# A change to a kernel

A Trainium2 kernel in Tile for eight cores. Each change is traced through the code before it is run; then its result is given, and at the end why.

## The inputs

From the reference program:

~~~python
kernel_name = 'mk_adj_resnorm_d1_adj_r2_33b9d9'
_drawn_inputs = setup_float32
def setup_float32(seed: int=0):
    np.random.seed(seed)
    _w = jnp.asarray
    def _rec_inputs():
        import jax
        import jax.numpy as jnp
        _gk = jax.random.key(0)
        x = -0.0001538 + 1 * jax.random.normal(jax.random.fold_in(_gk, 1), (16, 512, 384), jnp.float32)
        _a = jax.random.bernoulli(jax.random.fold_in(_gk, 2), 0.03125, (16, 512, 512))
        _a = jnp.logical_or(_a, jnp.swapaxes(_a, -1, -2))
        _a = jnp.logical_or(_a, jnp.eye(512, dtype=bool))
        _af = _a.astype(jnp.float32)
        _af = _af * jax.random.uniform(jax.random.fold_in(_gk, 3), (16, 512, 512), jnp.float32, 0.05, 4.42607)
        adj = _af
        return (x, adj)
    x, adj = _rec_inputs()
    def _L0_gnn_setup():
        import jax, jax.numpy as jnp
        import numpy as np
        NUM_HEADS = 12
        HIDDEN = 384
        HEAD = HIDDEN // NUM_HEADS
        SCALE = HIDDEN ** (-0.5)
        key = jax.random.key(0)
        ks = jax.random.split(key, 8)
        B, N = (16, 256)
        std = HIDDEN ** (-0.5)
        return {'x': jax.random.normal(ks[0], (B, N, HIDDEN), dtype=jnp.float32), 'encoding_bias': jax.random.normal(ks[1], (B, N, N), dtype=jnp.float32), 'Wq': jax.random.normal(ks[2], (HIDDEN, HIDDEN), dtype=jnp.float32) * std, 'Wk': jax.random.normal(ks[3], (HIDDEN, HIDDEN), dtype=jnp.float32) * std, 'Wv': jax.random.normal(ks[4], (HIDDEN, HIDDEN), dtype=jnp.float32) * std, 'bv': jax.random.normal(ks[5], (HIDDEN,), dtype=jnp.float32) * 0.01, 'Wo': jax.random.normal(ks[6], (HIDDEN, HIDDEN), dtype=jnp.float32) * std, 'bo': jax.random.normal(ks[7], (HIDDEN,), dtype=jnp.float32) * 0.01}
    _L0_gnn_all = _L0_gnn_setup()
    _L0_gnn_in = {k: v for k, v in _L0_gnn_all.items() if k in ('Wq', 'Wk', 'Wv', 'bv', 'Wo', 'bo')}
    del _L0_gnn_all
    return {'x': x, 'adj': adj, 'L0_gnn_Wq': _L0_gnn_in['Wq'], 'L0_gnn_Wk': _L0_gnn_in['Wk'], 'L0_gnn_Wv': _L0_gnn_in['Wv'], 'L0_gnn_bv': _L0_gnn_in['bv'], 'L0_gnn_Wo': _L0_gnn_in['Wo'], 'L0_gnn_bo': _L0_gnn_in['bo']}
def setup_float32(seed=0):
    import zlib
    import numpy as np
    out = dict(_drawn_inputs(seed))
    spreads = {}
    factors = {'L0_gnn_bv': 5.148, 'L0_gnn_bo': 5.682}
    for name, (base, spread) in spreads.items():
        noise = np.random.default_rng([zlib.crc32(name.encode()), seed]).standard_normal(out[name].shape)
        drawn = base * np.exp(spread * noise) if base else spread * noise
        out[name] = jnp.asarray(drawn.astype(out[name].dtype))
    for name, factor in factors.items():
        out[name] = (out[name] * factor).astype(out[name].dtype)
    return out
def setup_inputs():
    return {k: jnp.asarray(v).astype(jnp.bfloat16) for k, v in setup_float32(0).items()}
~~~

## The kernel

This version passes the check below.

~~~python
from concourse import mybir
import concourse.bass as bass
from concourse.masks import make_identity
F32 = mybir.dt.float32
BF = mybir.dt.bfloat16
AF = mybir.ActivationFunctionType
ALU = mybir.AluOpType
ET = mybir.EngineType
NB, N, C, H, D = 2, 512, 384, 12, 32
NT = N // 128
SCALE = float(C) ** -0.5
EPS = 1e-5
PBUFS = 20
DUE0, DT, D_M, D_PV, D_FIN, SLACK = 5907, 2170, 2221, 7427, 7184, 0
class Plan:
    HOP = 200
    def __init__(self, rings):
        self.rings, self.t, self.names = rings, {}, []
    def add(self, name, eng, fn, deps=(), alloc=None, n=1, frees=(), soft=(), kind=None, ready=0, lat=0, due=1e9):
        self.t[name] = dict(eng=eng, fn=fn, deps=list(deps), alloc=alloc, n=n, frees=list(frees), soft=list(soft), kind=kind, ready=ready, lat=lat, due=due)
        self.names.append(name)
    def order(self, slack=150):
        t = self.t
        succ = {k: [] for k in t}
        for k, v in t.items():
            for d in v["deps"] + v["soft"]:
                succ[d].append(k)
        prio = {}
        def due(k):
            if k not in prio:
                v = t[k]
                late = min((due(s) - self.HOP for s in succ[k]), default=1e9)
                prio[k] = min(v["due"], late) - min(v["eng"].values()) - v["lat"]
            return prio[k]
        for k in t:
            due(k)
        free, end, eng_of, kind = {}, {}, {}, None
        ring = {r: [] for r in self.rings}
        released = {}
        left, out = list(t), []
        while left:
            cand = []
            for k in left:
                v = t[k]
                if any(d not in end for d in v["deps"]):
                    continue
                rt = 0
                if v["alloc"]:
                    R = ring[v["alloc"]]
                    idx = len(R) + v["n"] - 1 - self.rings[v["alloc"]]
                    if idx >= 0:
                        if R[idx] not in released:
                            continue
                        rt = released[R[idx]]
                best = None
                for e, d in v["eng"].items():
                    s = max(free.get(e, 0), v["ready"], rt + self.HOP)
                    for p in v["deps"]:
                        s = max(s, end[p] + t[p]["lat"] + (60 if eng_of[p] == e else self.HOP))
                    if v["kind"] and kind and e == "PE" and v["kind"] != kind:
                        d += 110
                    if best is None or s + d < best[1] + best[2]:
                        best = (e, s, d)
                cand.append((best[1], prio[k], k, best))
            s0, _, _, b0 = min(cand)
            k, b = min((c for c in cand if c[3][0] == b0[0] and c[0] <= s0 + slack), key=lambda c: (c[1], c[0]))[2:]
            e, s, d = b
            v = t[k]
            end[k], eng_of[k], free[e] = s + d, e, s + d
            if v["kind"] and e == "PE":
                kind = v["kind"]
            if v["alloc"]:
                for i in range(v["n"]):
                    ring[v["alloc"]].append((k, i))
                if v["alloc"] == "M":
                    for q in succ[k]:
                        prio[q] = min(prio[q], s)
            for tile, who in [(f, w) for f, w in v["frees"]]:
                if all(w in end for w in who):
                    released[tile] = max(end[w] for w in who)
            left.remove(k)
            out.append((s, k, e))
        out.sort(key=lambda o: o[0])
        self.end = end
        return out
def input_shard_spec():
    return {}
def kernel(tc, ins, outs):
    nc = tc.nc
    x, adj, out = ins["x"], ins["adj"], outs[0]
    Wq, Wk, Wv, Wo = (ins["L0_gnn_" + n] for n in ("Wq", "Wk", "Wv", "Wo"))
    bv, bo = ins["L0_gnn_bv"], ins["L0_gnn_bo"]
    with (
        tc.sbuf_pool(name="cst", bufs=1) as cst,
        tc.sbuf_pool(name="pp", bufs=PBUFS) as ppool,
        tc.sbuf_pool(name="wk", bufs=3) as wk,
        tc.psum_pool(name="psS", bufs=3) as psS,
        tc.psum_pool(name="psM", bufs=2) as psM,
    ):
        x_sb = [cst.tile([128, NT, C], BF, name=f"x{b}") for b in range(NB)]
        xb_sb = [cst.tile([128, NT, C], BF, name=f"xb{b}") for b in range(NB)]
        a_sb = [cst.tile([128, NT, N], BF, name=f"a{b}") for b in range(NB)]
        wqk_sb = [cst.tile([128, 2, C], BF, name=f"wqk{g}") for g in range(3)]
        w_sb = {k: cst.tile([128, 3, C], BF, name=f"w{k}") for k in "vo"}
        xT = [cst.tile([128, 3, N], BF, name=f"xT{b}") for b in range(NB)]
        wqkT = [cst.tile([128, 2, 3, 128], BF, name=f"wqkT{g}") for g in range(3)]
        wvT = cst.tile([128, 3, C], BF, name="wvT")
        woT = cst.tile([128, 3, C], BF, name="woT")
        qT = [[cst.tile([128, N], BF, name=f"qT{b}{g}") for g in range(3)] for b in range(NB)]
        kT = [[cst.tile([128, N], BF, name=f"kT{b}{g}") for g in range(3)] for b in range(NB)]
        E = [[cst.tile([128, 2, NT, 128], BF, name=f"E{b}{i}") for i in range(2)] for b in range(NB)]
        V = [[cst.tile([128, H, D + 1], BF, name=f"V{b}{m}") for m in range(NT)] for b in range(NB)]
        osb = [[cst.tile([128, C], BF, name=f"o{b}{t}") for t in range(NT)] for b in range(NB)]
        CW = [C] * 7 + [C + 2]
        res = [cst.tile([128, CW[u]], BF, name=f"res{u}") for u in range(8)]
        recv = [cst.tile([128, 8, CW[u]], BF, name=f"recv{u}") for u in range(8)]
        rall = cst.tile([128, 24, 4], F32, name="rall")
        chk = cst.tile([128, 24, 4], F32, name="chk")
        cnt = cst.tile([128, 4], F32, name="cnt")
        amn = [cst.tile([128, NT * N // 2], BF, name=f"amn{b}") for b in range(NB)]
        esum = cst.tile([128, 4], F32, name="esum")
        flag = cst.tile([1, 1], mybir.dt.int32, name="flag")
        ones = cst.tile([128, 1], BF, name="ones")
        bvb = cst.tile([128, C], BF, name="bvb")
        bob = cst.tile([128, C], BF, name="bob")
        ident = cst.tile([128, 128], BF, name="ident")
        mhalf = cst.tile([128, 1], F32, name="mhalf")
        pid = nc.sync.partition_id()
        xs, as_ = x[bass.ds(pid * 2, 2)], adj[bass.ds(pid * 2, 2)]
        xr = lambda b, t0, t1: xs[b, t0 * 128 : t1 * 128].rearrange("(t p) c -> p t c", p=128)
        nc.sync.dma_start(out=x_sb[0][:, 0:2], in_=xr(0, 0, 2))
        nc.scalar.dma_start(out=wqk_sb[0][:, 0], in_=Wq[0:128])
        nc.scalar.dma_start(out=wqk_sb[0][:, 1], in_=Wk[0:128])
        nc.sync.dma_start(out=x_sb[0][:, 2:4], in_=xr(0, 2, 4))
        nc.sync.dma_start(out=a_sb[0][:], in_=as_[0].rearrange("(t p) c -> p t c", p=128))
        nc.sync.dma_start(out=w_sb["v"][:], in_=Wv.rearrange("(t p) c -> p t c", p=128))
        nc.sync.dma_start(out=bvb[:], in_=bv[None, :].to_broadcast([128, C]))
        for g in (1, 2):
            nc.sync.dma_start(out=wqk_sb[g][:, 0], in_=Wq[g * 128 : (g + 1) * 128])
            nc.sync.dma_start(out=wqk_sb[g][:, 1], in_=Wk[g * 128 : (g + 1) * 128])
        nc.sync.dma_start(out=x_sb[1][:], in_=xr(1, 0, 4))
        nc.sync.dma_start(out=bob[:], in_=bo[None, :].to_broadcast([128, C]))
        nc.sync.dma_start(out=a_sb[1][:], in_=as_[1].rearrange("(t p) c -> p t c", p=128))
        nc.sync.dma_start(out=w_sb["o"][:], in_=Wo.rearrange("(t p) c -> p t c", p=128))
        make_identity(nc, ident[:])
        for b in range(NB):
            for m in range(NT):
                nc.gpsimd.memset(V[b][m][:, :, D : D + 1], 1.0)
        nc.gpsimd.memset(mhalf[:], -0.5)
        nc.gpsimd.memset(ones[:], 1.0)
        nc.gpsimd.memset(res[7][:, C:], 0.0)
        nc.scalar.preload_act_table_set("exp_and_others")
        EV = {"DVE": nc.vector.tensor_copy, "ACT": lambda out, in_: nc.scalar.activation(out=out, in_=in_, func=AF.Copy), "POOL": nc.gpsimd.tensor_copy}
        ELT = {"DVE": nc.vector, "POOL": nc.gpsimd}
        T = {}
        plan = Plan({"S": 3, "M": 2, "P": PBUFS})
        add = plan.add
        def mtile(key, shape, dt):
            T[key] = psM.tile(shape, dt, name="m", tag="m")
            return T[key]
        def transposes(name, blocks, dst, deps, ready=0, a=None, early=False, ev_name=None):
            n = len(blocks)
            def pe(e):
                ps = mtile(name, [128, 1024], BF)
                for i, blk in enumerate(blocks):
                    nc.tensor.transpose(ps[:, i * 128 : (i + 1) * 128], blk, ident[:])
            def ev(e):
                s = T.pop(name)[:, : n * 128]
                EV[e](out=dst, in_=s if a is None else s.rearrange("p (a n) -> p a n", a=a))
            add(name, {"PE": 66 * n + 5}, pe, deps, alloc="M", kind="f", ready=ready)
            engs = {"DVE": 70 + int(0.52 * 128 * n), "ACT": 180 + int(0.7 * 128 * n)}
            add(name + ".e", engs, ev, [name], frees=[((name, 0), [name + ".e"])])
        def proj(b, g, i, early=False):
            dst = (qT, kT)[i][b][g]
            name = f"{'qk'[i]}{b}{g}"
            def pe(e):
                ps = mtile(name, [128, N], F32)
                for ct in range(3):
                    nc.tensor.matmul(ps[:], lhsT=wqkT[g][:, i, ct, :], rhs=xT[b][:, ct, :], start=(ct == 0), stop=(ct == 2))
            def ev(e):
                EV[e](out=dst[:], in_=T.pop(name)[:])
            add(name, {"PE": 790}, pe, [f"wqk{g}.e", f"xt{b}0.e", f"xt{b}1.e"], alloc="M", kind="f")
            engs = {"DVE": 600, "ACT": 480}
            add(name + ".e", engs, ev, [name], frees=[((name, 0), [name + ".e"])])
        def vproj(b, m):
            name = f"v{b}{m}"
            def pe(e):
                ps = mtile(name, [128, C], F32)
                for ct in range(3):
                    nc.tensor.matmul(ps[:], lhsT=xT[b][:, ct, m * 128 : (m + 1) * 128], rhs=wvT[:, ct, :], start=(ct == 0), stop=(ct == 2))
            def ev(e):
                nc.vector.tensor_tensor(
                    out=V[b][m][:, :, 0:D],
                    in0=T.pop(name)[:].rearrange("p (h d) -> p h d", h=H),
                    in1=bvb[:].rearrange("p (h d) -> p h d", h=H),
                    op=ALU.add,
                )
            add(name, {"PE": 595}, pe, ["wv0.e", "wv1.e", f"xt{b}{m // 2}.e"], alloc="M", kind="f")
            add(name + ".e", {"DVE": 470}, ev, [name], frees=[((name, 0), [name + ".e"])], ready=7300)
        def emake(b, i, ready):
            name = f"E{b}{i}"
            def pe(e):
                ps = mtile(name, [128, 1024], BF)
                for j in range(2):
                    for m in range(NT):
                        o0 = (j * NT + m) * 128
                        nc.tensor.transpose(ps[:, o0 : o0 + 128], a_sb[b][:, 2 * i + j, m * 128 : (m + 1) * 128], ident[:])
            def ev(e):
                nc.scalar.activation(out=E[b][i][:].rearrange("p a m n -> p (a m n)"), in_=T.pop(name)[:], func=AF.Exp, accum_out=esum[:, 2 * b + i : 2 * b + i + 1])
            add(name, {"PE": 560}, pe, [], alloc="M", kind="f", ready=ready)
            add(name + ".e", {"ACT": 1000}, ev, [name], frees=[((name, 0), [name + ".e"])])
        def xbadd(b, ready):
            def ew(e):
                ELT[e].tensor_tensor(out=xb_sb[b][:], in0=x_sb[b][:], in1=bob[:][:, None, :].to_broadcast([128, NT, C]), op=ALU.add)
            add(f"xb{b}", {"DVE": 870, "POOL": 3100}, ew, [], ready=ready)
        seq = [(b, t, g) for b in range(NB) for ts in (([0, 1], [2], [3]) if b == 0 else ([0], [1], [2], [3])) for g in range(3) for t in ts]
        NS = len(seq)
        slot = {s: k for k, s in enumerate(seq)}
        def attention(k):
            b, t, g = seq[k]
            def sc(e):
                S = [psS.tile([128, 2, NT, 128], F32, name="S", tag="S") for _ in range(2)]
                for m in range(NT):
                    for j in range(4):
                        r = slice(32 * j, 32 * j + 32)
                        nc.tensor.matmul(
                            S[j // 2][:, j % 2, m, :],
                            lhsT=kT[b][g][r, m * 128 : (m + 1) * 128],
                            rhs=qT[b][g][r, t * 128 : (t + 1) * 128],
                            start=True, stop=True, tile_position=(32 * j, 0),
                        )
                T["S", k] = S
            add(f"s{k}", {"PE": 270}, sc, [f"q{b}{g}.e", f"k{b}{g}.e"] + ([f"s{k - 1}"] if k else []), alloc="S", n=2, kind="r", due=DUE0 + DT * k)
            for s in range(2):
                def ex(e, s=s):
                    p = ppool.tile([128, 2, NT * 128], BF, name="p", tag="p")
                    nc.scalar.activation(out=p[:].rearrange("p a n -> p (a n)"), in_=T["S", k][s][:].rearrange("p a m n -> p (a m n)"), func=AF.Exp, scale=SCALE)
                    T["P", k, s] = p
                def mu(e, s=s):
                    p = T["P", k, s]
                    ELT[e].tensor_tensor(
                        out=p[:], in0=p[:],
                        in1=E[b][t // 2][:, t % 2].rearrange("p m n -> p (m n)")[:, None, :].to_broadcast([128, 2, NT * 128]),
                        op=ALU.mult,
                    )
                i = 2 * k + s
                add(f"x{i}", {"ACT": 905}, ex, [f"s{k}"] + ([f"x{i - 1}"] if i else []), alloc="P", due=DUE0 + DT * (k + 0.5 * s) + 1100, frees=[((f"s{k}", s), [f"x{i}"])])
                add(f"m{i}", {"POOL": 2080, "DVE": 605}, mu, [f"x{i}", f"E{b}{t // 2}.e"], due=DUE0 + DT * (k + 0.5 * s) + 1100 + D_M)
            def pv(e):
                O = mtile(("O", k), [128, 4, D + 1], F32)
                for j in range(4):
                    p = T["P", k, j // 2]
                    for m in range(NT):
                        nc.tensor.matmul(O[:, j, :], lhsT=p[:, j % 2, m * 128 : (m + 1) * 128], rhs=V[b][m][:, 4 * g + j, :], start=(m == 0), stop=(m == NT - 1))
            def recip(e):
                nc.vector.reciprocal(out=rall[:, k, :][:, :, None], in_=T["O", k][:, :, D : D + 1])
            def norm(e):
                nc.vector.tensor_tensor(
                    out=osb[b][t][:, g * 128 : (g + 1) * 128].rearrange("p (h d) -> p h d", h=4),
                    in0=T.pop(("O", k))[:, :, 0:D], in1=rall[:, k, :][:, :, None].to_broadcast([128, 4, D]), op=ALU.mult,
                )
            add(f"pv{k}", {"PE": 390}, pv, [f"m{2 * k}", f"m{2 * k + 1}"] + [f"v{b}{m}.e" for m in range(NT)],
                alloc="M", kind="f", frees=[((f"x{2 * k + s}", 0), [f"pv{k}"]) for s in range(2)], due=DUE0 + DT * (k + 0.5) + D_PV)
            add(f"r{k}", {"DVE": 90}, recip, [f"pv{k}"])
            add(f"n{k}", {"DVE": 205}, norm, [f"r{k}"], frees=[((f"pv{k}", 0), [f"n{k}"])])
        def finish(b, t):
            u = b * NT + t
            last = u == 2 * NT - 1
            ks = [slot[b, t, g] for g in range(3)]
            oT = cst.tile([128, 3, 128], BF, name=f"oT{u}")
            y_sb = cst.tile([128, C], F32, name=f"y{u}")
            rs = wk.tile([128, 1], F32, name="rs", tag=f"rs{u}")
            mv = wk.tile([128, 2], F32, name="mv", tag=f"mv{u}")
            ob = lambda g: osb[b][t][:, g * 128 : (g + 1) * 128]
            if last:
                transposes(f"oa{u}", [ob(0), ob(1)], oT[:, 0:2, :].rearrange("p a n -> p (a n)"), [f"n{ks[0]}", f"n{ks[1]}"])
                transposes(f"ob{u}", [ob(2)], oT[:, 2, :], [f"n{ks[2]}"])
            else:
                transposes(f"ob{u}", [ob(0), ob(1), ob(2)], oT[:].rearrange("p a n -> p (a n)"), [f"n{k}" for k in ks])
            def y1(e):
                y = mtile(("y", u), [128, C], F32)
                nc.tensor.matmul(y[:], lhsT=ident[:], rhs=xb_sb[b][:, t, :], start=True, stop=False)
                for ct in range(2):
                    nc.tensor.matmul(y[:], lhsT=oT[:, ct, :], rhs=woT[:, ct, :], start=False, stop=False)
                if not last:
                    y2(e)
            def y2(e):
                nc.tensor.matmul(T["y", u][:], lhsT=oT[:, 2, :], rhs=woT[:, 2, :], start=False, stop=True)
            wo = ["wo0.e", "wo1.e", f"xb{b}"]
            if last:
                add(f"y1{u}", {"PE": 600}, y1, [f"oa{u}.e"] + wo, alloc="M", kind="f")
                add(f"y{u}", {"PE": 200}, y2, [f"y1{u}", f"ob{u}.e"], kind="f")
                yt = f"y1{u}"
            else:
                add(f"y{u}", {"PE": 810}, y1, [f"ob{u}.e"] + wo, alloc="M", kind="f")
                yt = f"y{u}"
            st = wk.tile([128, 6], F32, name="st", tag=f"st{u}")
            def bn(e):
                nc.vector.bn_stats(out=st[:], in_=T["y", u][:])
            def ba(e):
                nc.vector.bn_aggr(out=mv[:], in_=st[:])
            def yc(e):
                EV[e](out=y_sb[:], in_=T["y", u][:])
            def rstd(e):
                nc.gpsimd.tensor_scalar(out=rs[:], in0=mv[:, 1:2], scalar1=EPS, scalar2=None, op0=ALU.add)
                nc.gpsimd.tensor_tensor(out=rs[:], in0=rs[:], in1=mhalf[:], op=ALU.pow)
            def apply(e):
                src = T["y", u] if last else y_sb
                ELT[e].tensor_scalar(out=res[u][:, 0:C], in0=src[:], scalar1=mv[:, 0:1], scalar2=rs[:], op0=ALU.subtract, op1=ALU.mult)
            def send(e):
                parts = [(slice(0, 64), u), (slice(64, 128), u + 1)] if last else [(slice(0, 128), u)]
                inc = [cc.remote_dma_broadcast_einops(recv[u][p], res[u][p], remote_sem=cc.sems[i], repeat="R p f -> S p R f") for p, i in parts]
                for n, (p, i) in zip(inc, parts):
                    cc.wait_inc(cc.sems[i], n, acquire=[recv[u][p]])
                    nc.sync.dma_start(out=out.rearrange("(r b) (t p) c -> b t p r c", b=NB, p=128)[b, t, p], in_=recv[u][p, :, 0:C])
            add(f"bn{u}", {"DVE": 470}, bn, [f"y{u}"], due=DUE0 + DT * ks[2] + D_FIN)
            add(f"ba{u}", {"DVE": 75}, ba, [f"bn{u}"])
            if last:
                add(f"rs{u}", {"POOL": 780}, rstd, [f"ba{u}"])
                add(f"ap{u}", {"DVE": 590}, apply, [f"rs{u}"], frees=[((yt, 0), [f"ap{u}"])])
            else:
                add(f"yc{u}", {"ACT": 380, "DVE": 470}, yc, [f"y{u}"], frees=[((yt, 0), [f"yc{u}", f"bn{u}"])])
                add(f"rs{u}", {"POOL": 780}, rstd, [f"ba{u}"])
                add(f"ap{u}", {"DVE": 400, "POOL": 1620}, apply, [f"rs{u}", f"yc{u}"])
            plan.t[f"bn{u}"]["frees"] = plan.t.get(f"yc{u}", plan.t[f"ap{u}"])["frees"]
            add(f"snd{u}", {"POOL": 50}, send, [f"ap{u}"], lat=540)
            add(f"dma{u}", {"DMA": 2200}, None, [f"snd{u}"], lat=1350)
            add(f"sto{u}", {"DMA": 2400}, None, [f"dma{u}"])
        def amin(b):
            def f(e):
                src, w = a_sb[b][:].rearrange("p t n -> p (t n)"), NT * N // 2
                ELT[e].tensor_tensor(out=amn[b][:, 0:w], in0=src[:, 0:w], in1=src[:, w : 2 * w], op=ALU.min)
                while w > 64:
                    w //= 2
                    ELT[e].tensor_tensor(out=amn[b][:, 0:w], in0=amn[b][:, 0:w], in1=amn[b][:, w : 2 * w], op=ALU.min)
            add(f"am{b}", {"DVE": 1450, "POOL": 4200}, f, [], ready=(6100, 11600)[b])
        def chain(name, deps, ops):
            for i, (f, d) in enumerate(ops):
                add(f"{name}{i}", {"DVE": d}, f, [f"{name}{i - 1}"] if i else deps)
            return f"{name}{len(ops) - 1}"
        def in_range(k0, k1, count):
            r, ck = (z[:, k0:k1, :].rearrange("p k h -> p (k h)") for z in (rall, chk))
            V_, d = nc.vector, 70 + 4 * (k1 - k0)
            return [
                (lambda e: V_.tensor_scalar(out=ck, in0=r, scalar1=1.0 / N - 2e-6, scalar2=None, op0=ALU.is_lt), d),
                (lambda e: V_.scalar_tensor_tensor(out=ck, in0=r, scalar=1.0 / N + 2e-6, in1=ck, op0=ALU.is_gt, op1=ALU.add), d),
                (lambda e: V_.scalar_tensor_tensor(out=ck, in0=r, scalar=1e-30, in1=ck, op0=ALU.is_ge, op1=ALU.mult), d),
                (lambda e: V_.scalar_tensor_tensor(out=ck, in0=r, scalar=1e5, in1=ck, op0=ALU.is_le, op1=ALU.mult, accum_out=count), d + 70),
            ]
        def checks():
            V_, X = nc.vector, mybir.AxisListType.X
            c = lambda i: cnt[:, i : i + 1]
            e_ok = chain("ck", ["am0", "am1"] + [f"E{b}{i}.e" for b in range(NB) for i in range(2)], [
                (lambda e: V_.tensor_tensor(out=amn[0][:, 64:128], in0=amn[0][:, 0:64], in1=amn[1][:, 0:64], op=ALU.min), 100),
                (lambda e: V_.tensor_reduce(out=c(2), in_=amn[0][:, 64:128], axis=X, op=ALU.min), 130),
                (lambda e: V_.tensor_reduce(out=c(3), in_=esum[:], axis=X, op=ALU.add), 70),
                (lambda e: V_.tensor_scalar(out=c(3), in0=c(3), scalar1=1e25, scalar2=None, op0=ALU.is_le), 70),
                (lambda e: V_.scalar_tensor_tensor(out=c(2), in0=c(2), scalar=-57.0, in1=c(3), op0=ALU.is_ge, op1=ALU.mult), 70),
            ])
            early = chain("cl", [e_ok] + [f"n{k}" for k in range(NS - 1)], in_range(0, NS - 1, c(0)) + [(lambda e: V_.tensor_tensor(out=c(0), in0=c(0), in1=c(2), op=ALU.mult), 70)])
            return chain("cz", [early, f"n{NS - 1}"], in_range(NS - 1, NS, c(1)) + [
                (lambda e: V_.tensor_scalar(out=res[7][:, C : C + 1], in0=c(1), scalar1=c(0), scalar2=95.5, op0=ALU.add, op1=ALU.is_lt), 80),
            ])
        def warm(e):
            ps = mtile("warm", [128, 512], F32)
            for i in range(6):
                nc.tensor.matmul(ps[:], lhsT=wz[:, 0:128], rhs=wz[:], start=True, stop=True)
        wz = cst.tile([128, 512], BF, name="wz")
        nc.vector.memset(wz[:], 0.0)
        xblk = lambda b, h: [x_sb[b][:, t, ct * 128 : (ct + 1) * 128] for ct in range(3) for t in (2 * h, 2 * h + 1)]
        for h, rdy in ((0, 3900), (1, 4500)):
            transposes(f"xt0{h}", xblk(0, h), xT[0][:, :, h * 256 : h * 256 + 256], [], rdy, a=3, early=True)
        wblk = lambda g: [wqk_sb[g][:, k, ct * 128 : (ct + 1) * 128] for k in range(2) for ct in range(3)]
        for g, rdy in ((0, 3100), (1, 7900), (2, 8500)):
            transposes(f"wqk{g}", wblk(g), wqkT[g][:].rearrange("p a c d -> p (a c d)"), [], rdy, early=(g == 0))
        sblk = lambda k, ct, dt: w_sb[k][:, dt, ct * 128 : (ct + 1) * 128]
        for k, dst, rdy in (("v", wvT, 7000), ("o", woT, 12500)):
            transposes(f"w{k}0", [sblk(k, ct, dt) for ct in (0, 1) for dt in range(3)], dst[:, 0:2, :].rearrange("p a n -> p (a n)"), [], rdy)
            transposes(f"w{k}1", [sblk(k, 2, dt) for dt in range(3)], dst[:, 2, :], [], rdy)
        for h in range(2):
            transposes(f"xt1{h}", xblk(1, h), xT[1][:, :, h * 256 : h * 256 + 256], [], 9700, a=3)
        for b in range(NB):
            for g in range(3):
                for i in (1, 0):
                    proj(b, g, i, early=(b == 0 and g == 0))
            for i in range(2):
                emake(b, i, (6100, 11600)[b])
            for m in range(NT):
                vproj(b, m)
            xbadd(b, 10000)
        for k in range(NS):
            attention(k)
        for b in range(NB):
            amin(b)
            for t in range(NT):
                finish(b, t)
        plan.t["snd7"]["deps"].append(checks())
        for u in range(1, 8):
            plan.t[f"dma{u}"]["soft"].append(f"sto{u - 1}")
        def guarded():
            a_f = cst.tile([128, N], F32, name="a_f")
            e_b = cst.tile([128, N], BF, name="e_b")
            eT = cst.tile([128, NT, 128], BF, name="eT")
            sm = cst.tile([128, 8], F32, name="sm")
            qs = cst.tile([128, 128], BF, name="qs")
            ks = cst.tile([128, N], BF, name="ks")
            vs = cst.tile([128, NT, 128], BF, name="vs")
            og = cst.tile([128, 128], BF, name="og")
            flat = lambda u: recv[u][:].rearrange("p r c -> p (r c)")[:, 0 : 3 * N]
            qf, kf = (flat(u).rearrange("p (g n) -> p g n", g=3) for u in (0, 1))
            vf = flat(2).rearrange("p (m c) -> p m c", m=NT)
            oT_all = flat(3)
            xi, ai, y_b = x_sb[0], a_sb[0], res[0]
            with tc.For_i(0, 16) as bb:
                nc.sync.dma_start(out=xi[:], in_=x[bass.ds(bb, 1)].rearrange("o (t p) c -> p (o t) c", p=128))
                nc.sync.dma_start(out=ai[:], in_=adj[bass.ds(bb, 1)].rearrange("o (t p) c -> p (o t) c", p=128))
                for h in range(2):
                    ps = psM.tile([128, 6, 128], BF, name="gx", tag="m")
                    for i in range(6):
                        nc.tensor.transpose(ps[:, i, :], xi[:, 2 * h + i % 2, (i // 2) * 128 : (i // 2 + 1) * 128], ident[:])
                    nc.vector.tensor_copy(out=xT[0][:, :, h * 256 : h * 256 + 256], in_=ps[:].rearrange("p (a t) n -> p a (t n)", a=3))
                for g in range(3):
                    for i, dst in ((0, qf), (1, kf)):
                        ps = psM.tile([128, N], F32, name="gq", tag="m")
                        for ct in range(3):
                            nc.tensor.matmul(ps[:], lhsT=wqkT[g][:, i, ct, :], rhs=xT[0][:, ct, :], start=(ct == 0), stop=(ct == 2))
                        nc.vector.tensor_copy(out=dst[:, g, :], in_=ps[:])
                for m in range(NT):
                    ps = psM.tile([128, C], F32, name="gv", tag="m")
                    for ct in range(3):
                        nc.tensor.matmul(ps[:], lhsT=xT[0][:, ct, m * 128 : (m + 1) * 128], rhs=wvT[:, ct, :], start=(ct == 0), stop=(ct == 2))
                    nc.vector.tensor_tensor(out=vf[:, m, :], in0=ps[:], in1=bvb[:], op=ALU.add)
                with tc.For_i(0, NT * 3) as tg:
                    tt, gg = tg // 3, tg % 3
                    nc.vector.tensor_copy(out=qs[:], in_=qf[:, bass.ds(gg, 1), bass.ds(tt * 128, 128)].rearrange("p o n -> p (o n)"))
                    nc.vector.tensor_copy(out=ks[:], in_=kf[:, bass.ds(gg, 1), :].rearrange("p o n -> p (o n)"))
                    nc.vector.tensor_copy(out=vs[:], in_=vf[:, :, bass.ds(gg * 128, 128)])
                    for j in range(4):
                        r = slice(32 * j, 32 * j + 32)
                        S = psM.tile([128, N], F32, name="gs", tag="m")
                        nc.tensor.matmul(S[:], lhsT=qs[r, :], rhs=ks[r, :], start=True, stop=True, tile_position=(32 * j, 0))
                        nc.vector.scalar_tensor_tensor(out=a_f[:], in0=S[:], scalar=SCALE, in1=ai[:, bass.ds(tt, 1), :].rearrange("p o n -> p (o n)"), op0=ALU.mult, op1=ALU.add)
                        nc.vector.tensor_reduce(out=sm[:, 0:1], in_=a_f[:], axis=mybir.AxisListType.X, op=ALU.max)
                        nc.vector.tensor_reduce(out=sm[:, 1:2], in_=a_f[:], axis=mybir.AxisListType.X, op=ALU.min)
                        nc.vector.tensor_tensor(out=sm[:, 2:3], in0=sm[:, 0:1], in1=sm[:, 1:2], op=ALU.subtract)
                        nc.vector.tensor_tensor(out=sm[:, 2:3], in0=sm[:, 2:3], in1=sm[:, 0:1], op=ALU.logical_or)
                        nc.vector.tensor_scalar(out=sm[:, 3:4], in0=sm[:, 0:1], scalar1=-3e38, scalar2=-1.0, op0=ALU.max, op1=ALU.mult)
                        nc.scalar.activation(out=e_b[:], in_=a_f[:], func=AF.Exp, bias=sm[:, 3:4], accum_out=sm[:, 4:5])
                        nc.vector.tensor_scalar(out=sm[:, 4:5], in0=sm[:, 4:5], scalar1=1e-30, scalar2=None, op0=ALU.max)
                        nc.vector.reciprocal(out=sm[:, 5:6], in_=sm[:, 4:5])
                        nc.vector.tensor_tensor(out=sm[:, 5:6], in0=sm[:, 5:6], in1=sm[:, 2:3], op=ALU.mult)
                        ps = psM.tile([128, NT, 128], BF, name="ge", tag="m")
                        for m in range(NT):
                            nc.tensor.transpose(ps[:, m, :], e_b[:, m * 128 : (m + 1) * 128], ident[:])
                        nc.vector.tensor_copy(out=eT[:], in_=ps[:])
                        O = psM.tile([128, D], F32, name="go", tag="m")
                        for m in range(NT):
                            nc.tensor.matmul(O[:], lhsT=eT[:, m, :], rhs=vs[:, m, r], start=(m == 0), stop=(m == NT - 1))
                        nc.vector.tensor_scalar(out=og[:, r], in0=O[:], scalar1=sm[:, 5:6], scalar2=None, op0=ALU.mult)
                    ps = psM.tile([128, 128], BF, name="gt", tag="m")
                    nc.tensor.transpose(ps[:], og[:], ident[:])
                    nc.vector.tensor_copy(out=oT_all[:, bass.ds(tg * 128, 128)], in_=ps[:])
                with tc.For_i(0, NT) as tt:
                    nc.vector.tensor_copy(out=eT[:, 0:3, :].rearrange("p c n -> p (c n)"), in_=oT_all[:, bass.ds(tt * 384, 384)])
                    nc.vector.tensor_tensor(out=xb_sb[0][:, 0, :], in0=xi[:, bass.ds(tt, 1), :].rearrange("p o n -> p (o n)"), in1=bob[:], op=ALU.add)
                    y = psM.tile([128, C], F32, name="gy", tag="m")
                    nc.tensor.matmul(y[:], lhsT=ident[:], rhs=xb_sb[0][:, 0, :], start=True, stop=False)
                    for ct in range(3):
                        nc.tensor.matmul(y[:], lhsT=eT[:, ct, :], rhs=woT[:, ct, :], start=False, stop=(ct == 2))
                    st = cst.tile([128, 6], F32, name="gst")
                    nc.vector.bn_stats(out=st[:], in_=y[:])
                    nc.vector.bn_aggr(out=sm[:, 6:8], in_=st[:])
                    nc.gpsimd.tensor_scalar(out=sm[:, 0:1], in0=sm[:, 7:8], scalar1=EPS, scalar2=None, op0=ALU.add)
                    nc.gpsimd.tensor_tensor(out=sm[:, 0:1], in0=sm[:, 0:1], in1=mhalf[:], op=ALU.pow)
                    nc.vector.tensor_scalar(out=y_b[:, 0:C], in0=y[:], scalar1=sm[:, 6:7], scalar2=sm[:, 0:1], op0=ALU.subtract, op1=ALU.mult)
                    nc.sync.dma_start(out=out[bass.ds(bb, 1)].rearrange("o (t p) c -> (o t) p c", p=128)[bass.ds(tt, 1)].rearrange("o p c -> p (o c)"), in_=y_b[:, 0:C])
        with tc.collective(replica_groups=[list(range(8))], shared_outs=[r[:] for r in recv], sems=9) as cc:
            with tc.manual_schedule(engines={ET.PE, ET.Activation, ET.DVE, ET.Pool}):
                warm(None)
                for s, k, e in plan.order(SLACK):
                    if plan.t[k]["fn"] is not None:
                        plan.t[k]["fn"](e)
        bad = psM.tile([1, 8], F32, name="bad", tag="m")
        nc.tensor.matmul(bad[:], lhsT=ones[:], rhs=recv[7][:, :, C], start=True, stop=True)
        nc.vector.tensor_reduce(out=flag[:], in_=bad[:], axis=mybir.AxisListType.X, op=ALU.max)
        v = nc.values_load(flag[0:1, 0:1], min_val=0, max_val=128)
        with tc.If(v > 0):
            guarded()
~~~

## The check

Each version is built for the chip and then run in the instruction-level simulator with its race detector on. The run must end, and the outputs must be finite and agree with the reference within bounds. A version can fail by a data race, a semaphore race, a deadlock, NaN or inf, wrong values, a read of memory that it has not written, or a refusal by the build. The simulator fills memory that was never written with NaN and refuses most reads of bytes that still belong to an earlier tile. Tile gives a tile its slot at its first write; tiles of one tag take their slots in the order in which the code first writes them, while other ready work may be reordered; a deadlock over slots is found when the kernel is built.

## Change 1, to the kernel above

~~~diff
--- before.py
+++ after.py
@@ -11,78 +11,29 @@
 SCALE = float(C) ** -0.5
 EPS = 1e-5
 PBUFS = 20
-DUE0, DT, D_M, D_PV, D_FIN, SLACK = 5907, 2170, 2221, 7427, 7184, 0
-class Plan:
-    HOP = 200
-    def __init__(self, rings):
-        self.rings, self.t, self.names = rings, {}, []
-    def add(self, name, eng, fn, deps=(), alloc=None, n=1, frees=(), soft=(), kind=None, ready=0, lat=0, due=1e9):
-        self.t[name] = dict(eng=eng, fn=fn, deps=list(deps), alloc=alloc, n=n, frees=list(frees), soft=list(soft), kind=kind, ready=ready, lat=lat, due=due)
-        self.names.append(name)
-    def order(self, slack=150):
-        t = self.t
-        succ = {k: [] for k in t}
-        for k, v in t.items():
-            for d in v["deps"] + v["soft"]:
-                succ[d].append(k)
-        prio = {}
-        def due(k):
-            if k not in prio:
-                v = t[k]
-                late = min((due(s) - self.HOP for s in succ[k]), default=1e9)
-                prio[k] = min(v["due"], late) - min(v["eng"].values()) - v["lat"]
-            return prio[k]
-        for k in t:
-            due(k)
-        free, end, eng_of, kind = {}, {}, {}, None
-        ring = {r: [] for r in self.rings}
-        released = {}
-        left, out = list(t), []
-        while left:
-            cand = []
-            for k in left:
-                v = t[k]
-                if any(d not in end for d in v["deps"]):
-                    continue
-                rt = 0
-                if v["alloc"]:
-                    R = ring[v["alloc"]]
-                    idx = len(R) + v["n"] - 1 - self.rings[v["alloc"]]
-                    if idx >= 0:
-                        if R[idx] not in released:
-                            continue
-                        rt = released[R[idx]]
-                best = None
-                for e, d in v["eng"].items():
-                    s = max(free.get(e, 0), v["ready"], rt + self.HOP)
-                    for p in v["deps"]:
-                        s = max(s, end[p] + t[p]["lat"] + (60 if eng_of[p] == e else self.HOP))
-                    if v["kind"] and kind and e == "PE" and v["kind"] != kind:
-                        d += 110
-                    if best is None or s + d < best[1] + best[2]:
-                        best = (e, s, d)
-                cand.append((best[1], prio[k], k, best))
-            s0, _, _, b0 = min(cand)
-            k, b = min((c for c in cand if c[3][0] == b0[0] and c[0] <= s0 + slack), key=lambda c: (c[1], c[0]))[2:]
-            e, s, d = b
-            v = t[k]
-            end[k], eng_of[k], free[e] = s + d, e, s + d
-            if v["kind"] and e == "PE":
-                kind = v["kind"]
-            if v["alloc"]:
-                for i in range(v["n"]):
-                    ring[v["alloc"]].append((k, i))
-                if v["alloc"] == "M":
-                    for q in succ[k]:
-                        prio[q] = min(prio[q], s)
-            for tile, who in [(f, w) for f, w in v["frees"]]:
-                if all(w in end for w in who):
-                    released[tile] = max(end[w] for w in who)
-            left.remove(k)
-            out.append((s, k, e))
-        out.sort(key=lambda o: o[0])
-        self.end = end
-        return out
+ORDER = """
+wqk0:P xt00:P wqk0.e:D xt00.e:A xt01:P xt01.e:D k00:P k00.e:A q00:P E00:P q00.e:A wqk1:P s0:P E00.e:A wqk2:P
+wqk1.e:D xb0:D x0:A am0:G wqk2.e:D k01:P s1:P k01.e:D q01:P x1:A q01.e:D q02:P x2:A s2:P q02.e:D wv0:P x3:A
+m1:D wv0.e:D x4:A k02:P s3:P k02.e:D wv1:P x5:A xb1:G wo1:P wv1.e:D wo1.e:D v00:P xt10:P x6:A m2:D s4:P v00.e:D
+x7:A m0:G E01:P x8:A xt10.e:D v02:P E01.e:A x9:A m5:D m8:D s5:P wo0:P v02.e:D m7:D wo0.e:D v03:P x10:A v01:P
+v03.e:D m9:D m4:G s6:P x11:A x12:A x13:A v01.e:D xt11:P xt11.e:D pv0:P r0:D pv4:P n0:D r4:D s7:P x14:A q10:P
+x15:A n4:D pv2:P m6:G m3:D q10.e:D r2:D n2:D m11:D s8:P pv1:P r1:D n1:D pv3:P r3:D am1:G x16:A m10:G x17:A n3:D
+pv5:P s9:P r5:D k10:P x18:A m13:G n5:D m17:D m16:G ob1:P k10.e:D s10:P ob1.e:D m12:D pv8:P y1:P r8:D x19:A n8:D
+bn1:D ba1:D x20:A m14:G yc1:A rs1:G k11:P k11.e:D x21:A pv6:P s11:P ob0:P r6:D x22:A n6:D ap1:D ob0.e:D m15:D
+E11:P m22:D q11:P E11.e:A x23:A s12:P q12:P q11.e:D m21:D snd1:G y0:P q12.e:D x24:A bn0:D k12:P yc0:D m20:G
+ba0:D rs0:G s13:P m23:D pv7:P x25:A k12.e:A r7:D x26:A E10:P n7:D E10.e:A x27:A v11:P s14:P ap0:D m19:D x28:A
+v11.e:D pv10:P v12:P m24:D r10:D n10:D ob2:P v12.e:D v10:P ob2.e:A s15:P m27:D y2:P x29:A snd0:G m18:G m26:D
+v10.e:D m29:D x30:A pv9:P s16:P yc2:A bn2:D r9:D ba2:D m25:G pv11:P x31:A n9:D m30:D m28:G r11:D x32:A v13:P
+n11:D ob3:P x33:A v13.e:D s17:P ob3.e:D x34:A m31:D y3:P pv13:P m32:D rs2:G bn3:D yc3:A r13:D ap2:G s18:P
+pv14:P snd2:G ba3:D rs3:G m33:D n13:D pv12:P ck0:D r14:D ap3:D n14:D pv16:P x35:A x36:A s19:P x37:A r12:D m35:D
+n12:D pv15:P x38:A r16:D m34:D n16:D r15:D n15:D x39:A pv17:P r17:D snd3:G ck1:D n17:D ob4:P ck2:D s20:P
+ob4.e:D ob5:P ob5.e:D x40:A y4:P m39:D m36:G y5:P m37:G s21:P bn4:D ba4:D bn5:D x41:A yc4:A ba5:D rs4:G pv18:P
+ck3:D ap4:D m41:D x42:A rs5:G snd4:G s22:P m38:D yc5:A r18:D pv19:P n18:D ck4:D ap5:D x43:A r19:D m40:G m43:D
+x44:A m42:D s23:P x45:A pv20:P snd5:G m44:G r20:D n19:D n20:D m45:D ob6:P ob6.e:D x46:A pv21:P pv22:P r21:D
+x47:A m46:G n21:D r22:D y6:P m47:D n22:D bn6:D pv23:P cl0:D ba6:D r23:D yc6:A cl1:D n23:D cl2:D cl3:D oa7:P
+ob7:P oa7.e:A cl4:D rs6:G ap6:D y17:P ob7.e:A y7:P bn7:D ba7:D cz0:D cz1:D cz2:D cz3:D snd6:G cz4:D rs7:G ap7:D
+snd7:G
+""".split()
 def input_shard_spec():
     return {}
 def kernel(tc, ins, outs):
@@ -153,8 +104,9 @@
         EV = {"DVE": nc.vector.tensor_copy, "ACT": lambda out, in_: nc.scalar.activation(out=out, in_=in_, func=AF.Copy), "POOL": nc.gpsimd.tensor_copy}
         ELT = {"DVE": nc.vector, "POOL": nc.gpsimd}
         T = {}
-        plan = Plan({"S": 3, "M": 2, "P": PBUFS})
-        add = plan.add
+        steps = {}
+        def add(name, fn):
+            steps[name] = fn
         def mtile(key, shape, dt):
             T[key] = psM.tile(shape, dt, name="m", tag="m")
             return T[key]
@@ -167,9 +119,9 @@
             def ev(e):
                 s = T.pop(name)[:, : n * 128]
                 EV[e](out=dst, in_=s if a is None else s.rearrange("p (a n) -> p a n", a=a))
-            add(name, {"PE": 66 * n + 5}, pe, deps, alloc="M", kind="f", ready=ready)
+            add(name, pe)
             engs = {"DVE": 70 + int(0.52 * 128 * n), "ACT": 180 + int(0.7 * 128 * n)}
-            add(name + ".e", engs, ev, [name], frees=[((name, 0), [name + ".e"])])
+            add(name + ".e", ev)
         def proj(b, g, i, early=False):
             dst = (qT, kT)[i][b][g]
             name = f"{'qk'[i]}{b}{g}"
@@ -179,9 +131,9 @@
                     nc.tensor.matmul(ps[:], lhsT=wqkT[g][:, i, ct, :], rhs=xT[b][:, ct, :], start=(ct == 0), stop=(ct == 2))
             def ev(e):
                 EV[e](out=dst[:], in_=T.pop(name)[:])
-            add(name, {"PE": 790}, pe, [f"wqk{g}.e", f"xt{b}0.e", f"xt{b}1.e"], alloc="M", kind="f")
+            add(name, pe)
             engs = {"DVE": 600, "ACT": 480}
-            add(name + ".e", engs, ev, [name], frees=[((name, 0), [name + ".e"])])
+            add(name + ".e", ev)
         def vproj(b, m):
             name = f"v{b}{m}"
             def pe(e):
@@ -195,8 +147,8 @@
                     in1=bvb[:].rearrange("p (h d) -> p h d", h=H),
                     op=ALU.add,
                 )
-            add(name, {"PE": 595}, pe, ["wv0.e", "wv1.e", f"xt{b}{m // 2}.e"], alloc="M", kind="f")
-            add(name + ".e", {"DVE": 470}, ev, [name], frees=[((name, 0), [name + ".e"])], ready=7300)
+            add(name, pe)
+            add(name + ".e", ev)
         def emake(b, i, ready):
             name = f"E{b}{i}"
             def pe(e):
@@ -207,12 +159,12 @@
                         nc.tensor.transpose(ps[:, o0 : o0 + 128], a_sb[b][:, 2 * i + j, m * 128 : (m + 1) * 128], ident[:])
             def ev(e):
                 nc.scalar.activation(out=E[b][i][:].rearrange("p a m n -> p (a m n)"), in_=T.pop(name)[:], func=AF.Exp, accum_out=esum[:, 2 * b + i : 2 * b + i + 1])
-            add(name, {"PE": 560}, pe, [], alloc="M", kind="f", ready=ready)
-            add(name + ".e", {"ACT": 1000}, ev, [name], frees=[((name, 0), [name + ".e"])])
+            add(name, pe)
+            add(name + ".e", ev)
         def xbadd(b, ready):
             def ew(e):
                 ELT[e].tensor_tensor(out=xb_sb[b][:], in0=x_sb[b][:], in1=bob[:][:, None, :].to_broadcast([128, NT, C]), op=ALU.add)
-            add(f"xb{b}", {"DVE": 870, "POOL": 3100}, ew, [], ready=ready)
+            add(f"xb{b}", ew)
         seq = [(b, t, g) for b in range(NB) for ts in (([0, 1], [2], [3]) if b == 0 else ([0], [1], [2], [3])) for g in range(3) for t in ts]
         NS = len(seq)
         slot = {s: k for k, s in enumerate(seq)}
@@ -230,7 +182,7 @@
                             start=True, stop=True, tile_position=(32 * j, 0),
                         )
                 T["S", k] = S
-            add(f"s{k}", {"PE": 270}, sc, [f"q{b}{g}.e", f"k{b}{g}.e"] + ([f"s{k - 1}"] if k else []), alloc="S", n=2, kind="r", due=DUE0 + DT * k)
+            add(f"s{k}", sc)
             for s in range(2):
                 def ex(e, s=s):
                     p = ppool.tile([128, 2, NT * 128], BF, name="p", tag="p")
@@ -244,8 +196,8 @@
                         op=ALU.mult,
                     )
                 i = 2 * k + s
-                add(f"x{i}", {"ACT": 905}, ex, [f"s{k}"] + ([f"x{i - 1}"] if i else []), alloc="P", due=DUE0 + DT * (k + 0.5 * s) + 1100, frees=[((f"s{k}", s), [f"x{i}"])])
-                add(f"m{i}", {"POOL": 2080, "DVE": 605}, mu, [f"x{i}", f"E{b}{t // 2}.e"], due=DUE0 + DT * (k + 0.5 * s) + 1100 + D_M)
+                add(f"x{i}", ex)
+                add(f"m{i}", mu)
             def pv(e):
                 O = mtile(("O", k), [128, 4, D + 1], F32)
                 for j in range(4):
@@ -259,10 +211,9 @@
                     out=osb[b][t][:, g * 128 : (g + 1) * 128].rearrange("p (h d) -> p h d", h=4),
                     in0=T.pop(("O", k))[:, :, 0:D], in1=rall[:, k, :][:, :, None].to_broadcast([128, 4, D]), op=ALU.mult,
                 )
-            add(f"pv{k}", {"PE": 390}, pv, [f"m{2 * k}", f"m{2 * k + 1}"] + [f"v{b}{m}.e" for m in range(NT)],
-                alloc="M", kind="f", frees=[((f"x{2 * k + s}", 0), [f"pv{k}"]) for s in range(2)], due=DUE0 + DT * (k + 0.5) + D_PV)
-            add(f"r{k}", {"DVE": 90}, recip, [f"pv{k}"])
-            add(f"n{k}", {"DVE": 205}, norm, [f"r{k}"], frees=[((f"pv{k}", 0), [f"n{k}"])])
+            add(f"pv{k}", pv)
+            add(f"r{k}", recip)
+            add(f"n{k}", norm)
         def finish(b, t):
             u = b * NT + t
             last = u == 2 * NT - 1
@@ -288,11 +239,11 @@
                 nc.tensor.matmul(T["y", u][:], lhsT=oT[:, 2, :], rhs=woT[:, 2, :], start=False, stop=True)
             wo = ["wo0.e", "wo1.e", f"xb{b}"]
             if last:
-                add(f"y1{u}", {"PE": 600}, y1, [f"oa{u}.e"] + wo, alloc="M", kind="f")
-                add(f"y{u}", {"PE": 200}, y2, [f"y1{u}", f"ob{u}.e"], kind="f")
+                add(f"y1{u}", y1)
+                add(f"y{u}", y2)
                 yt = f"y1{u}"
             else:
-                add(f"y{u}", {"PE": 810}, y1, [f"ob{u}.e"] + wo, alloc="M", kind="f")
+                add(f"y{u}", y1)
                 yt = f"y{u}"
             st = wk.tile([128, 6], F32, name="st", tag=f"st{u}")
             def bn(e):
@@ -313,19 +264,16 @@
                 for n, (p, i) in zip(inc, parts):
                     cc.wait_inc(cc.sems[i], n, acquire=[recv[u][p]])
                     nc.sync.dma_start(out=out.rearrange("(r b) (t p) c -> b t p r c", b=NB, p=128)[b, t, p], in_=recv[u][p, :, 0:C])
-            add(f"bn{u}", {"DVE": 470}, bn, [f"y{u}"], due=DUE0 + DT * ks[2] + D_FIN)
-            add(f"ba{u}", {"DVE": 75}, ba, [f"bn{u}"])
+            add(f"bn{u}", bn)
+            add(f"ba{u}", ba)
             if last:
-                add(f"rs{u}", {"POOL": 780}, rstd, [f"ba{u}"])
-                add(f"ap{u}", {"DVE": 590}, apply, [f"rs{u}"], frees=[((yt, 0), [f"ap{u}"])])
+                add(f"rs{u}", rstd)
+                add(f"ap{u}", apply)
             else:
-                add(f"yc{u}", {"ACT": 380, "DVE": 470}, yc, [f"y{u}"], frees=[((yt, 0), [f"yc{u}", f"bn{u}"])])
-                add(f"rs{u}", {"POOL": 780}, rstd, [f"ba{u}"])
-                add(f"ap{u}", {"DVE": 400, "POOL": 1620}, apply, [f"rs{u}", f"yc{u}"])
-            plan.t[f"bn{u}"]["frees"] = plan.t.get(f"yc{u}", plan.t[f"ap{u}"])["frees"]
-            add(f"snd{u}", {"POOL": 50}, send, [f"ap{u}"], lat=540)
-            add(f"dma{u}", {"DMA": 2200}, None, [f"snd{u}"], lat=1350)
-            add(f"sto{u}", {"DMA": 2400}, None, [f"dma{u}"])
+                add(f"yc{u}", yc)
+                add(f"rs{u}", rstd)
+                add(f"ap{u}", apply)
+            add(f"snd{u}", send)
         def amin(b):
             def f(e):
                 src, w = a_sb[b][:].rearrange("p t n -> p (t n)"), NT * N // 2
@@ -333,10 +281,10 @@
                 while w > 64:
                     w //= 2
                     ELT[e].tensor_tensor(out=amn[b][:, 0:w], in0=amn[b][:, 0:w], in1=amn[b][:, w : 2 * w], op=ALU.min)
-            add(f"am{b}", {"DVE": 1450, "POOL": 4200}, f, [], ready=(6100, 11600)[b])
+            add(f"am{b}", f)
         def chain(name, deps, ops):
             for i, (f, d) in enumerate(ops):
-                add(f"{name}{i}", {"DVE": d}, f, [f"{name}{i - 1}"] if i else deps)
+                add(f"{name}{i}", f)
             return f"{name}{len(ops) - 1}"
         def in_range(k0, k1, count):
             r, ck = (z[:, k0:k1, :].rearrange("p k h -> p (k h)") for z in (rall, chk))
@@ -394,9 +342,7 @@
             amin(b)
             for t in range(NT):
                 finish(b, t)
-        plan.t["snd7"]["deps"].append(checks())
-        for u in range(1, 8):
-            plan.t[f"dma{u}"]["soft"].append(f"sto{u - 1}")
+        checks()
         def guarded():
             a_f = cst.tile([128, N], F32, name="a_f")
             e_b = cst.tile([128, N], BF, name="e_b")
@@ -477,9 +423,9 @@
         with tc.collective(replica_groups=[list(range(8))], shared_outs=[r[:] for r in recv], sems=9) as cc:
             with tc.manual_schedule(engines={ET.PE, ET.Activation, ET.DVE, ET.Pool}):
                 warm(None)
-                for s, k, e in plan.order(SLACK):
-                    if plan.t[k]["fn"] is not None:
-                        plan.t[k]["fn"](e)
+                for step in ORDER:
+                    name, e = step.split(":")
+                    steps[name]({"P": "PE", "A": "ACT", "D": "DVE", "G": "POOL"}[e])
         bad = psM.tile([1, 8], F32, name="bad", tag="m")
         nc.tensor.matmul(bad[:], lhsT=ones[:], rhs=recv[7][:, :, C], start=True, stop=True)
         nc.vector.tensor_reduce(out=flag[:], in_=bad[:], axis=mybir.AxisListType.X, op=ALU.max)
~~~

### Trace

1. Hunks in order.
 - `class Plan` and the `DUE0 ... SLACK` constants go; a module string `ORDER` of `name:engine` words arrives.
 - `add` becomes `add(name, fn)`, filling `steps`; ring sizes and dependency lists vanish.
 - Every `add(...)` in `transposes`, `proj`, `vproj`, `emake`, `xbadd`, `attention`, `finish`, `amin` and `chain` loses its engines, deps, alloc and frees. Function bodies stay.
 - The `dma{u}` and `sto{u}` entries, which had `None` functions, go.
 - `plan.t["snd7"]["deps"].append(checks())` becomes `checks()`.
 - The run loop reads `ORDER` and maps P, A, D, G to engine names.
 Touched: the issue order of the four manually scheduled engines, hence psM tag "m" (2 slots), psS tag "S" (3 slots), pool "p" (20 slots). No shape, index or semaphore number changes.

2. Does any removed name survive? `plan`, `DUE0`, `D_M`, `D_PV`, `D_FIN` and `SLACK` occur only in removed lines. `engs`, `wo`, `yt` and `e_ok` are harmless locals, and `e_ok` still comes from `chain`'s return. `PBUFS` stays. Python names resolve.

3. Does every word name a step, and is each step there? The families x0..x47, m0..m47, s0..s23, pv/r/n 0..23 are complete. So are wqk0-2, xt00-11, wv, wo, six q, six k, four E, eight v, xb0-1, am0-1, and ob0-7 with oa7. `y17` is `f"y1{u}"` at u=7 while `y1` is u=1, so they do not collide. yc0-6 exist and the last tile has none. `in_range` gives 4 ops and one is appended, so cl0-4 and cz0-4 match; `ck` has its own list of five ops, so ck0-4 match. snd0-7 are all listed.

4. With deps gone, a read listed before its write would miss its producer. First trips: `k00` follows wqk0.e, xt00.e and xt01.e; `s0` follows k00.e and q00.e. `s2` (g=1) follows k01.e, q01.e; `s4` (g=2) follows q02.e, k02.e. For b=1, `q10` follows xt10.e and xt11.e; s12 follows k10.e and q10.e; s13 follows k11.e, q11.e; s14 follows q12.e, k12.e. Closed by those positions.

5. E and V: m0..m11 and every other t=0,1 multiply of b=0 use E00, whose E00.e precedes m1. The t=2,3 multiplies start with m13, after E01.e. m24 follows E10.e, m36 follows E11.e. pv0 comes after v00.e, v02.e, v03.e, v01.e. The first b=1 product, pv13, comes after v11.e, v12.e, v10.e and `v13.e:D`.

6. Do both multiplies precede each pv? pv0: m1, m0. pv4: m8, m9. pv2: m5, m4. pv1: m2, m3. pv5: m11, m10. pv9: m19, then `m18:G`, before pv9. pv12: m24, `m25:G`. pv17: m35, `m34:D`. pv20: m41, `m40:G`. pv23: m46, m47. Each is listed in time.

7. Slot deadlock on "S": step k writes tiles 2k and 2k+1, needing x(2k-3) and x(2k-2). s1: x0. s2: x1, x2 (`x2:A s2:P`). s3: x3, x4. s8: x13, x14. s11: x19, x20. s17: x31, x32. s22: x41, x42. s23: x43, x44. All are earlier words, and every x(2k), x(2k+1) follows s(k). No cycle. Three 4 KiB tiles plus two 2 KiB slots are still 8 banks.

8. Tag "m": it is enough that tile n-2 is drained ahead of each tile n. Opening run: warm, wqk0, xt00, xt01 (after wqk0.e), k00 (after xt00.e), q00 (after xt01.e), E00 (after k00.e), wqk1 (after q00.e), wqk2 (after E00.e). Middle: ob1 has pv5 as tile n-2, with n5 before it; y1 has k10's successor ob1.

9. Correction to step 8: the tiles there run pv5, k10, ob1, pv8, y1. The drain to look for is n5 for ob1, k10.e for pv8, ob1.e for y1, n8 for k11, bn1 and yc1 for pv6. All precede. Further, all earlier words too: q11.e for y0, yc0 and bn0 for pv7, k12.e for E10, n7 for v11, E10.e for pv10, ob2.e for y2, yc2 and bn2 for pv11, n11 for ob3, bn3 and yc3 for pv14, n13 for pv12, n14 for pv16, n12 for pv15.

10. Tail of "m": pv17 after n16, ob4 after n15, ob5 after n17, y4 after ob4.e, y5 after ob5.e, pv18 after yc4 and bn4, pv19 after bn5 and `yc5:A`, pv20 after n18, ob6 after n19, pv21 after n20, pv22 after ob6.e, y6 after n21, pv23 after n22, oa7 after bn6 and yc6, ob7 after n23, y17 after oa7.e. `bad` then takes ob7's slot, drained by ob7.e. A wait for a slot always points to an earlier word.

11. Pool "p": it is enough that x(n) follows pv0 to pv((n-20)//2). x20 follows pv0, x30 pv5, x34 pv7, x38 pv9, x44 pv12, x46 pv13. Clear.

12. Finishing: slots k are t0 = 0,2,4; t1 = 1,3,5; t2 = 6,7,8; t3 = 9..11, then 12..23 in threes. ob0 follows n4, n2, n0; ob1 n1, n3, n5; ob2 n6, n7, n8; ob5 n15..n17; ob7 n23. y1 follows wo0.e, wo1.e and xb0. Each ap follows its rs and yc; ap7 reads T["y",7] after bn7, ba7, rs7.

13. Is an engine illegal? G is given to m, am, xb1, rs, ap2 and snd only. ap2 has u=2, so `src` is `y_sb` in SBUF. The Trainium skill's PSUM page bars GpSimd from PSUM; no G step reads it.

14. Row tiles in one bank: in `sc`, j picks a tile by `j // 2` and a 2 KiB half by `j % 2`, so within one step each row tile has its own bank, which answers the PSUM page's warning for the matmuls of that step.

15. Checks and sends: cl0 follows n22 and ck4 and reads rall 0..22; cz0 follows r23 and n23; cz4 follows cl4 and writes `res[7][:, C]` before `snd7:G`. snd1 precedes snd0, but each uses `cc.sems[u]`, with 7 and 8 for the last; all cores run the same list. The internals of `cc` are not printed.

16. The riskiest access is the slot reuse of tag "m" now that no planner guards it; `n5:D ... ob1:P` and its siblings close it, since every drain precedes the reuse. Data order itself still comes from Tile's tracking of the unchanged bodies. No fault was found, so the forecast is a pass.

Verdict before the run: it passes the check (chance of passing: 95 in 100).

### Result

The version was refused by the build.

~~~text
AssertionError: tensor_tensor on nc.gpsimd: min with in0 dt.bfloat16, in1 dt.bfloat16 and out dt.bfloat16 has no Pool-engine datapath: with a floating-point out the Pool engine runs only pow, or add, subtract and mult on floating-point inputs (neuron-cc: NCC_IBIR766 "the Pool engine only supports pow/add/subtract/mult for float TensorTensor", or NCC_IXCG966 / NCC_IXCG083 when in0 is a 32- or 64-bit integer); use nc.vector.tensor_tensor
~~~

## Trying a fix

The message names a `tensor_tensor` on nc.gpsimd with `min` and bf16 for in0, in1 and out. The Pool engine has no datapath for that; with a floating-point output it runs only pow, add, subtract and mult. In `amin(b)`, both the first operation and the halving loop call `ELT[e].tensor_tensor` with `op=ALU.min` on bf16 tiles. `ELT["POOL"]` is nc.gpsimd. The change's `ORDER` lists `am0:G` and `am1:G`, and the run loop turns G into POOL. A repair has to send both steps to the Vector engine. Changing the two words does so and keeps the fixed list; hard-coding nc.vector in `amin` would leave the list false. The other G steps use mult, add, pow, or subtract followed by mult.

~~~diff
--- before.py
+++ after.py
@@ -14,9 +14,9 @@
 ORDER = """
 wqk0:P xt00:P wqk0.e:D xt00.e:A xt01:P xt01.e:D k00:P k00.e:A q00:P E00:P q00.e:A wqk1:P s0:P E00.e:A wqk2:P
-wqk1.e:D xb0:D x0:A am0:G wqk2.e:D k01:P s1:P k01.e:D q01:P x1:A q01.e:D q02:P x2:A s2:P q02.e:D wv0:P x3:A
+wqk1.e:D xb0:D x0:A am0:D wqk2.e:D k01:P s1:P k01.e:D q01:P x1:A q01.e:D q02:P x2:A s2:P q02.e:D wv0:P x3:A
 m1:D wv0.e:D x4:A k02:P s3:P k02.e:D wv1:P x5:A xb1:G wo1:P wv1.e:D wo1.e:D v00:P xt10:P x6:A m2:D s4:P v00.e:D
 x7:A m0:G E01:P x8:A xt10.e:D v02:P E01.e:A x9:A m5:D m8:D s5:P wo0:P v02.e:D m7:D wo0.e:D v03:P x10:A v01:P
 v03.e:D m9:D m4:G s6:P x11:A x12:A x13:A v01.e:D xt11:P xt11.e:D pv0:P r0:D pv4:P n0:D r4:D s7:P x14:A q10:P
-x15:A n4:D pv2:P m6:G m3:D q10.e:D r2:D n2:D m11:D s8:P pv1:P r1:D n1:D pv3:P r3:D am1:G x16:A m10:G x17:A n3:D
+x15:A n4:D pv2:P m6:G m3:D q10.e:D r2:D n2:D m11:D s8:P pv1:P r1:D n1:D pv3:P r3:D am1:D x16:A m10:G x17:A n3:D
 pv5:P s9:P r5:D k10:P x18:A m13:G n5:D m17:D m16:G ob1:P k10.e:D s10:P ob1.e:D m12:D pv8:P y1:P r8:D x19:A n8:D
 bn1:D ba1:D x20:A m14:G yc1:A rs1:G k11:P k11.e:D x21:A pv6:P s11:P ob0:P r6:D x22:A n6:D ap1:D ob0.e:D m15:D
~~~

Both `min` trees now run on the Vector engine, as the message asks, and no G step keeps a `min`. The new risk is a stall of that in-order engine: `am0` and `am1` wait only for the loads of `a_sb[0]` and `a_sb[1]`, which need no compute step, so no cycle arises. `ck0` still follows both. No tile or space total changes. A second refusal hidden by the first remains possible but unlikely. Chance of passing: 93 in 100.

The patched version passed the check.

The run confirms that the two words `am0:D` and `am1:D` are enough, though no run tested either alone; the patched version was not run on a chip. The patch cures the fault for the check: the two trees now run on the Vector engine. "The other G steps use mult, add, pow, or subtract followed by mult" leaves out `snd0` to `snd7`, which send and compute nothing.

## Why change 1 failed

The deciding rule is in the message: for a floating-point output, Pool's `tensor_tensor` is limited to a short list of operations, and the minimum is not on it. Before the change no printed line forbade Pool. `amin` offered `{"DVE": 1450, "POOL": 4200}`, and the planner took the engine with the earlier finish. That kernel built, so both steps must have gone to the Vector engine.

On a chip. The build refuses this version, so no program exists and nothing reaches a chip.

The trace in hindsight. Step 13 went wrong. It listed `am` among the G steps but tested them against the PSUM bar alone, and took it that any SBUF elementwise operation is legal on Pool. Setting out the operation of each G step beside its dtypes would have shown `am` as the odd one; knowing the builder's datapath rule then settles it.

Step 3 checked that names exist, not that each engine letter suits its function. Step 16's "No fault was found" falls with step 13. It named the reuse of tag "m" as the riskiest access, though moving the choice of engine from planner to table was the change that mattered. Step 1's list of what is touched names the issue order and leaves out the engine of each step. The slot orders of steps 7, 9, 10 and 11 hold on recount.

To carry over. When a fixed table takes over engine choice from a planner, pair each step's engine letter with its ALU operation and dtypes, since an option that the planner offered may never have been built. For floating-point `tensor_tensor` on Pool, this message allows only pow, or add, subtract and mult.
